# A change to a kernel

A Trainium2 kernel in Tile for eight cores. Each change is traced through the code before it is run; then its result is given, and at the end why.

## The inputs

From the reference program:

~~~python
kernel_name = 'mk_recurrent_d1_jaxref_r4_7fe1a6'
~~~

The reference program's inputs, by name, type and shape, before any split over the cores:

~~~text
L0_attn_u: bfloat16 [8, 1024, 256]
L0_attn_in_proj_w: bfloat16 [1156, 256]
L0_attn_conv_w: bfloat16 [640, 4]
L0_attn_conv_b: bfloat16 [640]
L0_attn_dt_bias: bfloat16 [4]
L0_attn_A_log: bfloat16 [4]
L0_attn_D: bfloat16 [4]
L0_attn_rms_w: bfloat16 [512]
L0_attn_out_w: bfloat16 [256, 512]
L0_ffn_gate_w: bfloat16 [16, 256]
L0_ffn_w_gate: bfloat16 [16, 256, 128]
L0_ffn_w_up: bfloat16 [16, 256, 128]
L0_ffn_w_down: bfloat16 [16, 128, 256]
L0_ffn_ws_gate: bfloat16 [256, 128]
L0_ffn_ws_up: bfloat16 [256, 128]
L0_ffn_ws_down: bfloat16 [128, 256]
~~~

## The kernel

This version passes the check below.

~~~python
import concourse.bass as bass
import concourse.tile as tile
from concourse import mybir
from concourse.libnrt import (
    PhysicalAddress,
    get_dma_mask_from_physical,
    logical_to_physical_core_id,
)
AF = mybir.ActivationFunctionType
OP = mybir.AluOpType
BF = mybir.dt.bfloat16
F32 = mybir.dt.float32
I32 = mybir.dt.int32
U32 = mybir.dt.uint32
AX = mybir.AxisListType
ET = mybir.EngineType
L = 1024
H = 256
NH = 4
E = 16
NB = 31
PIECES = [(0, 2), (2, 4), (4, 6), (6, 8)]
def input_shard_spec():
    return {"L0_attn_u": (("core_a", "core_b", "hbm"), None, None)}
def kernel(tc, ins, outs):
    nc = tc.nc
    out = outs[0]
    u = ins["L0_attn_u"]
    V, S, G, T = nc.vector, nc.scalar, nc.gpsimd, nc.tensor
    order = mybir.DependencyInfo(mybir.DependencyClass.NoSync, mybir.DependencyReason.DATA)
    def after(inst, dep):
        tc.add_manual_dep(inst.ins, dep.ins.name, order, reason="engine order")
    with (
        tc.tile_pool(name="const", bufs=1) as cp,
        tc.tile_pool(name="work", bufs=2) as wp,
        tc.tile_pool(name="xp", bufs=3) as xp,
        tc.tile_pool(name="rp", bufs=1) as rp,
        tc.tile_pool(name="ps", bufs=6, space=bass.MemoryType.PSUM) as pp,
        tc.tile_pool(name="pst", bufs=2, space=bass.MemoryType.PSUM) as pt,
        tc.manual_schedule(),
    ):
        def mm():
            return pp.tile([128, 512], F32, name="mm")
        def tpb():
            return pt.tile([128, 1024], BF, name="tpb")
        def shared_slot(name, n):
            return rp.tile([128, n], BF, name=name)[:]
        wi = ins["L0_attn_in_proj_w"]
        x = cp.tile([128, 8, H], BF, name="x")
        small = cp.tile([20, H], BF, name="small")
        cw = cp.tile([128, 5, 4], BF, name="cw")
        hv = cp.tile([128, 3, NH], BF, name="hv")
        winp = shared_slot("r4b", 2304).rearrange("p (e h) -> p e h", h=H)
        cbT = cp.tile([128, 5], BF, name="cbT")
        ow = cp.tile([128, 2, 512], BF, name="ow")
        rmsw = cp.tile([128, 4], BF, name="rmsw")
        W = cp.tile([128, E + 1, 3, 256], BF, name="W")
        xs = nc.dram_tensor("xs", [NB * 128, H], BF)
        eo = nc.dram_tensor("eo", [NB * 128, H], BF)
        zz = cp.tile([128, H], BF, name="zz")
        V.memset(zz[:].bitcast(U32), 0)
        for c in range(0, 8, 2):
            (nc.sync, nc.scalar)[c // 2 % 2].dma_start(
                out=x[:, c : c + 2, :],
                in_=u[0, c * 128 : (c + 2) * 128, :].rearrange("(c p) h -> p c h", p=128),
            )
        nc.scalar.dma_start(out=small[0:16, :], in_=ins["L0_ffn_gate_w"][:, :])
        nc.sync.dma_start(out=small[16:20, :], in_=wi[1152:1156, :])
        nc.sync.dma_start(out=winp[:, 4:9, :], in_=wi[512:1152, :].rearrange("(e p) h -> p e h", p=128))
        nc.sync.dma_start(out=winp[:, 0:4, :], in_=wi[0:512, :].rearrange("(e p) h -> p e h", p=128))
        nc.sync.dma_start(out=cw[:], in_=ins["L0_attn_conv_w"][:, :].rearrange("(e p) k -> p e k", p=128))
        for i, nm in enumerate(("dt_bias", "A_log", "D")):
            nc.sync.dma_start(out=hv[:, i, :], in_=ins["L0_attn_" + nm][:].partition_broadcast(128))
        nc.sync.dma_start(out=xs[:, :].rearrange("(b p) h -> p b h", p=128), in_=zz[:, None, :].broadcast_to([128, NB, H]))
        nc.sync.dma_start(out=cbT[:], in_=ins["L0_attn_conv_b"][:].rearrange("(e p) -> p e", p=128))
        nc.sync.dma_start(out=rmsw[:], in_=ins["L0_attn_rms_w"][:].rearrange("(c p) -> p c", p=128))
        for i, sh in enumerate(("gate", "up")):
            nc.sync.dma_start(out=W[:, E, i], in_=ins["L0_ffn_ws_" + sh][:, :].rearrange("(p k) m -> p (k m)", k=2))
            nc.sync.dma_start(out=W[:, 0:E, i], in_=ins["L0_ffn_w_" + sh][:].rearrange("e (p k) m -> p e (k m)", k=2))
        nc.sync.dma_start(out=W[:, E, 2], in_=ins["L0_ffn_ws_down"][:, :])
        nc.sync.dma_start(out=W[:, 0:E, 2], in_=ins["L0_ffn_w_down"][:].rearrange("e p h -> p e h"))
        nc.sync.dma_start(out=ow[:], in_=ins["L0_attn_out_w"][:, :].rearrange("(o p) c -> p o c", p=128))
        ident = cp.tile([128, 128], BF, name="ident")
        tri = cp.tile([128, 128], BF, name="tri")
        ustr = cp.tile([128, 128], BF, name="ustr")
        slt = cp.tile([128, 128], BF, name="slt")
        ones = cp.tile([128, 128], BF, name="ones")
        nones = cp.tile([128, 128], BF, name="nones")
        V.memset(ones[:], 1.0)
        V.memset(nones[:], -1.0)
        m32 = cp.tile([128, 32], BF, name="m32")
        V.memset(m32[:], 0.0)
        hm = cp.tile([128, 8], F32, name="hm")
        V.memset(hm[:], -0.5)
        eps5 = cp.tile([128, 1], F32, name="eps5")
        V.memset(eps5[:], 1e-5)
        one16 = cp.tile([128, E], F32, name="one16")
        V.memset(one16[:], 1.0)
        R = cp.tile([128, 128], BF, name="R")
        V.memset(R[96:128, :], 0.0)
        ioe = cp.tile([128, E], F32, name="ioe")
        iob = cp.tile([1, 32], F32, name="iob")
        G.affine_select(out=ident[:], in_=ones[:], pattern=[[-1, 128]], compare_op=OP.is_equal, fill=0.0, base=0, channel_multiplier=1)
        for part in range(3):
            G.affine_select(out=m32[part * 32 : part * 32 + 32, :], in_=nones[part * 32 : part * 32 + 32, 0:32], pattern=[[-1, 32]], compare_op=OP.is_equal, fill=0.0, base=0, channel_multiplier=1)
        G.iota(ioe[:], pattern=[[1, E]], base=0, channel_multiplier=0, allow_small_or_imprecise_dtypes=True)
        G.affine_select(out=slt[:], in_=ones[:], pattern=[[1, 128]], compare_op=OP.is_gt, fill=0.0, base=0, channel_multiplier=-1)
        G.affine_select(out=tri[:], in_=ones[:], pattern=[[1, 128]], compare_op=OP.is_ge, fill=0.0, base=0, channel_multiplier=-1)
        G.affine_select(out=ustr[:], in_=ones[:], pattern=[[-1, 128]], compare_op=OP.is_gt, fill=0.0, base=0, channel_multiplier=1)
        maskn = shared_slot("r8b", 4096)
        G.tensor_copy(out=maskn.rearrange("p (a i) -> p a i", i=128), in_=m32[:, :, None].broadcast_to([128, 32, 128]))
        G.iota(iob[:], pattern=[[1, 32]], base=0, channel_multiplier=0, allow_small_or_imprecise_dtypes=True)
        pj = cp.tile([128, 5, L + 3], BF, name="pj")
        G.memset(pj[:, :, 0:3], 0.0)
        dg = cp.tile([128, 20, 128], BF, name="dg")
        G.affine_select(out=dg[:], in_=cw[:].rearrange("p e k -> p (e k)")[:, :, None].broadcast_to([128, 20, 128]), pattern=[[0, 20], [-1, 128]], compare_op=OP.is_equal, fill=0.0, base=0, channel_multiplier=1)
        DI = cp.tile([128, NH, 128], BF, name="DI")
        G.affine_select(out=DI[:], in_=hv[:, 2, :, None].broadcast_to([128, NH, 128]), pattern=[[0, NH], [-1, 128]], compare_op=OP.is_equal, fill=0.0, base=0, channel_multiplier=1)
        CT0 = cp.tile([128, L], BF, name="CT0")
        G.memset(CT0[64:128, :], 0.0)
        BwZ, Ss = [], []
        for i in range(2):
            BwZ.append(cp.tile([128, NH, 128], BF, name=f"BwZ{i}"))
            G.memset(BwZ[i][:, :, 0:64], 0.0)
        for i in range(7):
            Ss.append(cp.tile([128, NH, 128], BF, name=f"S{i}"))
        st = cp.tile([128, 8, 6], F32, name="st")
        mv = cp.tile([128, 8, 2], F32, name="mv")
        rstd = cp.tile([128, 8], F32, name="rstd")
        nmean = cp.tile([128, 8], F32, name="nmean")
        xT = shared_slot("r4", 2048).rearrange("p (a b) -> p a b", a=2)
        xn = shared_slot("r4c", 2048).rearrange("p (c h) -> p c h", h=H)
        xnT = cp.tile([128, 2, L], BF, name="xnT")
        WT = cp.tile([128, 2, 1152], BF, name="WT")
        gdT = cp.tile([128, 2, 20], BF, name="gdT")
        for c in range(8):
            V.bn_stats(out=st[:, c, :], in_=x[:, c, :])
            V.bn_aggr(out=mv[:, c, :], in_=st[:, c, :])
        V.tensor_scalar(out=nmean[:], in0=mv[:, :, 0], scalar1=-1.0, scalar2=None, op0=OP.mult)
        S.activation(rstd[:, 0:1], eps5[:], AF.Sqrt)
        def transpose_tokens(src, dst, q, copy):
            ps = tpb()
            for hh in range(2):
                for c in range(4):
                    T.transpose(ps[:, (hh * 4 + c) * 128 : (hh * 4 + c + 1) * 128], src[:, q * 4 + c, hh::2], ident[:])
            copy(out=dst[:, :, q * 512 : (q + 1) * 512], in_=ps[:].rearrange("p (a b) -> p a b", a=2))
        transpose_tokens(x, xT, 0, S.copy)
        ps = tpb()
        for hh in range(2):
            T.transpose(ps[:, hh * 20 : hh * 20 + 20], small[:, hh::2], ident[0:20, 0:20])
        S.copy(out=gdT[:], in_=ps[:, 0:40].rearrange("p (a b) -> p a b", a=2))
        S.activation(rstd[:], mv[:, :, 1], AF.Sqrt, bias=eps5[:])
        transpose_tokens(x, xT, 1, S.copy)
        V.reciprocal(out=rstd[:], in_=rstd[:])
        for c in range(8):
            V.tensor_scalar(out=xn[:, c, :], in0=x[:, c, :], scalar1=nmean[:, c : c + 1], scalar2=rstd[:, c : c + 1], op0=OP.add, op1=OP.mult)
        def weights(e0, ne, copy):
            ps = tpb()
            for hh in range(2):
                for e in range(ne):
                    T.transpose(ps[:, (hh * ne + e) * 128 : (hh * ne + e + 1) * 128], winp[:, e0 + e, hh::2], ident[:])
            copy(out=WT[:, :, e0 * 128 : (e0 + ne) * 128], in_=ps[:, 0 : 256 * ne].rearrange("p (a b) -> p a b", a=2))
        weights(7, 2, S.copy)
        weights(4, 3, S.copy)
        sgps = mm()
        for hh in range(2):
            T.matmul(sgps[:, 0:16], lhsT=ones[:], rhs=gdT[:, hh, 0:16], start=(hh == 0), stop=(hh == 1))
        lps = mm()
        for c in range(8):
            for hh in range(2):
                T.matmul(lps[:, c * E : (c + 1) * E], lhsT=xT[:, hh, c * 128 : (c + 1) * 128], rhs=gdT[:, hh, 0:16], start=(hh == 0), stop=(hh == 1))
        lg = cp.tile([128, 8, E], F32, name="lg")
        V.tensor_tensor(out=lg[:], in0=sgps[:, None, 0:16].broadcast_to([128, 8, E]), in1=nmean[:, :, None].broadcast_to([128, 8, E]), op=OP.mult)
        V.tensor_tensor(out=lg[:], in0=lg[:], in1=lps[:, 0:128].rearrange("p (c e) -> p c e", c=8), op=OP.add)
        mx = cp.tile([128, 8, 8], F32, name="mx")
        ix = cp.tile([128, 8, 8], U32, name="ix")
        for c in range(8):
            V.max(out=mx[:, c, :], in_=lg[:, c, :])
        for c in range(8):
            V.max_index(out=ix[:, c, :], in_max=mx[:, c, :], in_values=lg[:, c, :])
        ixf = cp.tile([128, 8, 2], F32, name="ixf")
        V.tensor_copy(out=ixf[:], in_=ix[:, :, 0:2])
        oh = cp.tile([128, 2, 8, E], BF, name="oh")
        for k in range(2):
            V.tensor_tensor(out=oh[:, k], in0=ioe[:, None, :].broadcast_to([128, 8, E]), in1=ixf[:, :, k : k + 1].broadcast_to([128, 8, E]), op=OP.is_equal)
        msk = cp.tile([128, 8, E], BF, name="msk")
        V.tensor_tensor(out=msk[:], in0=oh[:, 0], in1=oh[:, 1], op=OP.add)
        transpose_tokens(xn, xnT, 0, S.copy)
        transpose_tokens(xn, xnT, 1, S.copy)
        dps = mm()
        for c in range(8):
            for hh in range(2):
                T.matmul(dps[:, c * NH : (c + 1) * NH], lhsT=xnT[:, hh, c * 128 : (c + 1) * 128], rhs=gdT[:, hh, 16:20], start=(hh == 0), stop=(hh == 1))
        dtr = cp.tile([128, 8, NH], F32, name="dtr")
        V.tensor_tensor(out=dtr[:], in0=dps[:, 0:32].rearrange("p (c h) -> p c h", c=8), in1=hv[:, None, 0, :].broadcast_to([128, 8, NH]), op=OP.add)
        sg = cp.tile([128, 8, 2], F32, name="sg")
        V.tensor_tensor(out=sg[:], in0=mx[:, :, 0:2], in1=rstd[:, :, None].broadcast_to([128, 8, 2]), op=OP.mult)
        V.tensor_scalar(out=sg[:], in0=sg[:], scalar1=-87.0, scalar2=None, op0=OP.max)
        def in_proj(e, q, copy):
            ps = mm()
            for hh in range(2):
                T.matmul(ps[:], lhsT=WT[:, hh, 512 + e * 128 : 640 + e * 128], rhs=xnT[:, hh, q * 512 : (q + 1) * 512], start=(hh == 0), stop=(hh == 1))
            copy(out=pj[:, e, 3 + q * 512 : 3 + (q + 1) * 512], in_=ps[:])
        rps = mm()
        nps = mm()
        def rank_matmuls():
            for c in range(8):
                T.matmul(nps[:, 0:E], lhsT=ones[:], rhs=msk[:, c, :], start=(c == 0), stop=(c == 7))
            T.matmul(rps[:, 0:128], lhsT=slt[:], rhs=msk[:].rearrange("p c e -> p (c e)"), start=True, stop=False, skip_group_check=True)
            for c in range(7):
                T.matmul(rps[:, (c + 1) * E : 128].rearrange("p (c e) -> p c e", e=E), lhsT=ones[:], rhs=msk[:, c : c + 1, :].broadcast_to([128, 7 - c, E]), start=False, stop=(c == 6), skip_group_check=True)
        S.activation(dtr[:], dtr[:], AF.Softplus)
        in_proj(4, 0, S.copy)
        rank_matmuls()
        nbi = cp.tile([128, E], I32, name="nbi")
        V.tensor_scalar(out=nbi[:], in0=nps[:, 0:E], scalar1=127.0, scalar2=None, op0=OP.add)
        V.tensor_single_scalar(out=nbi[:], in_=nbi[:], scalar=7, op=OP.arith_shift_right)
        nbf = cp.tile([128, E], F32, name="nbf")
        V.tensor_copy(out=nbf[:], in_=nbi[:])
        incl = cp.tile([128, E], F32, name="incl")
        V.tensor_tensor_scan(out=incl[:], data0=one16[:], data1=nbf[:], initial=0.0, op0=OP.mult, op1=OP.add)
        offs = cp.tile([128, E], F32, name="offs")
        V.tensor_tensor(out=offs[:], in0=incl[:], in1=nbf[:], op=OP.subtract)
        V.tensor_scalar(out=offs[:], in0=offs[:], scalar1=128.0, scalar2=None, op0=OP.mult)
        rk = cp.tile([128, 8, E], F32, name="rk")
        V.tensor_tensor(out=rk[:], in0=rps[:, 0:128].rearrange("p (c e) -> p c e", c=8), in1=offs[:, None, :].broadcast_to([128, 8, E]), op=OP.add)
        rk2 = cp.tile([128, 2, 8, E], F32, name="rk2")
        V.tensor_tensor(out=rk2[:], in0=oh[:], in1=rk[:, None].broadcast_to([128, 2, 8, E]), op=OP.mult)
        posf = cp.tile([128, 2, 8], F32, name="posf")
        V.reduce_sum(out=posf[:], in_=rk2[:], axis=AX.X)
        pos = cp.tile([128, 2, 8], I32, name="pos")
        V.tensor_copy(out=pos[:], in_=posf[:])
        for c in range(8):
            for k in range(2):
                i = G.indirect_dma_start(out=xs[:, :], out_offset=bass.IndirectOffsetOnAxis(ap=pos[:, k, c : c + 1], axis=0), in_=xn[:, c, :], in_offset=None)
                if c + k > 0:
                    tc.declare_no_dep(i.ins, group="sc", reason="distinct rows")
                tc.add_to_no_dep_group("sc", i.ins)
        in_proj(4, 1, S.copy)
        ea = cp.tile([128, NH], F32, name="ea")
        S.activation(ea[:], hv[:, 1, :], AF.Exp)
        S.activation(sg[:], sg[:], AF.Exp, scale=-1.0)
        dta = cp.tile([128, 8, NH], F32, name="dta")
        V.tensor_tensor(out=dta[:], in0=dtr[:], in1=ea[:, None, :].broadcast_to([128, 8, NH]), op=OP.mult)
        V.tensor_scalar(out=dta[:], in0=dta[:], scalar1=-1.0, scalar2=-110.0, op0=OP.mult, op1=OP.max)
        dap = cp.tile([128, 2, 3, 32], BF, name="dap")
        V.tensor_copy(out=dap[:, 0], in_=dta[:].rearrange("p c h -> p (c h)")[:, None, :].broadcast_to([128, 3, 32]))
        V.tensor_tensor(out=dap[:, 1], in0=dta[:].rearrange("p c h -> p (c h)")[:, None, :].broadcast_to([128, 3, 32]), in1=dap[:, 0], op=OP.subtract)
        for e in range(3):
            in_proj(e, 0, S.copy)
        ctp = mm()
        for part in range(2):
            T.matmul(ctp[0:96, 0:128], lhsT=dap[:, part].rearrange("p a b -> p (a b)"), rhs=tri[:], start=(part == 0), stop=(part == 1))
        cps = mm()
        for i, w in enumerate((ustr, ones)):
            for part in range(2):
                T.matmul(cps[:, i * 32 : (i + 1) * 32], lhsT=w[:], rhs=dap[:, part, 0], start=(part == 0), stop=(part == 1))
        r1 = cp.tile([96, 128], F32, name="r1")
        V.tensor_copy(out=R[0:96, :], in_=ctp[0:96, 0:128])
        V.tensor_tensor(out=r1[:], in0=ctp[0:96, 0:128], in1=R[0:96, :], op=OP.subtract)
        for p0 in (32, 64):
            V.tensor_copy(out=R[p0 : p0 + 32, :], in_=r1[p0 : p0 + 32, :])
        V.tensor_tensor(out=R[64:96, :], in0=r1[64:96, :], in1=R[64:96, :], op=OP.subtract)
        Rm = shared_slot("r8a", 4096)
        Lm = cp.tile([128, 8, NH, 128], BF, name="Lm")
        for q in range(4):
            V.tensor_tensor(out=Rm[:, q * 1024 : (q + 1) * 1024].rearrange("p (a i) -> p a i", i=128), in0=maskn[:, q * 1024 : (q + 1) * 1024].rearrange("p (a i) -> p a i", i=128), in1=R[:, None, :].broadcast_to([128, 8, 128]), op=OP.mult)
        dec = cp.tile([128, 2, 8, NH], F32, name="dec")
        S.activation(dec[:].rearrange("p a c h -> p (a c h)"), cps[:, 0:64], AF.Exp)
        ecT = cp.tile([32, 128], BF, name="ecT")
        S.activation(ecT[:], ctp[0:32, 0:128], AF.Exp)
        ecd = nc.dram_tensor("ecd", [32, 128], BF)
        nc.sync.dma_start(out=ecd[:, :], in_=ecT[:])
        ecb = cp.tile([128, 8, NH, 128], BF, name="ecb")
        nc.sync.dma_start(out=ecb[:].rearrange("p c h i -> p (c h i)"), in_=ecd[:, :].flatten().partition_broadcast(128))
        nbig = cp.tile([128, 128], BF, name="nbig")
        V.tensor_scalar(out=nbig[:], in0=ident[:], scalar1=-32768.0, scalar2=None, op0=OP.mult)
        cmp = cp.tile([1, 32, E], F32, name="cmp")
        V.tensor_tensor(out=cmp[:], in0=incl[0:1, None, :].broadcast_to([1, 32, E]), in1=iob[:, :, None].broadcast_to([1, 32, E]), op=OP.is_le)
        bxf = cp.tile([1, 32], F32, name="bxf")
        V.reduce_sum(out=bxf[:], in_=cmp[:], axis=AX.X)
        bx = cp.tile([1, 32], I32, name="bx")
        V.tensor_copy(out=bx[:], in_=bxf[:])
        weights(0, 4, S.copy)
        in_proj(3, 0, S.copy)
        for e in range(4):
            in_proj(e, 1, V.tensor_copy if e < 2 else S.copy)
        for c in range(8):
            ps = mm()
            T.matmul(ps[:], lhsT=nones[:], rhs=Rm[:, c * 512 : (c + 1) * 512], start=True, stop=False)
            T.matmul(ps[:], lhsT=R[:], rhs=maskn[:, c * 512 : (c + 1) * 512], start=False, stop=False)
            T.matmul(ps[:].rearrange("p (h i) -> p h i", h=NH), lhsT=nbig[:], rhs=ustr[:, None, :].broadcast_to([128, NH, 128]), start=False, stop=True)
            S.activation(Lm[:, c].rearrange("p h i -> p (h i)"), ps[:], AF.Exp)
        V.tensor_scalar(out=sg[:], in0=sg[:], scalar1=1.0, scalar2=None, op0=OP.add)
        V.reciprocal(out=sg[:], in_=sg[:])
        ssum = cp.tile([128, 8], F32, name="ssum")
        V.tensor_tensor(out=ssum[:], in0=sg[:, :, 0], in1=sg[:, :, 1], op=OP.add)
        V.tensor_scalar(out=ssum[:], in0=ssum[:], scalar1=1e-20, scalar2=None, op0=OP.add)
        V.reciprocal(out=ssum[:], in_=ssum[:])
        rw = cp.tile([128, 8, 2], F32, name="rw")
        V.tensor_tensor(out=rw[:], in0=sg[:], in1=ssum[:, :, None].broadcast_to([128, 8, 2]), op=OP.mult)
        V.tensor_scalar(out=rw[:], in0=rw[:], scalar1=2.5, scalar2=None, op0=OP.mult)
        zt = shared_slot("r8b", 4096).rearrange("p (h i) -> p h i", h=NH)
        xc = cp.tile([128, 5, L], BF, name="xc")
        ash = cp.tile([128, L], BF, name="ash")
        def conv(e, q):
            ps = mm()
            for k in range(4):
                T.matmul(ps[:], lhsT=dg[:, e * 4 + k, :], rhs=pj[:, e, q * 512 + k : q * 512 + k + 512], start=(k == 0), stop=(k == 3))
            S.activation(xc[:, e, q * 512 : (q + 1) * 512], ps[:], AF.Silu, bias=cbT[:, e : e + 1])
        def zproj(h, q):
            sl = slice(q * 512, (q + 1) * 512)
            ps = mm()
            for hh in range(2):
                T.matmul(ps[:], lhsT=WT[:, hh, h * 128 : (h + 1) * 128], rhs=xnT[:, hh, sl], start=(hh == 0), stop=(hh == 1))
            S.activation(zt[:, h, sl], ps[:], AF.Tanh, scale=0.5)
        def shared(q):
            sl = slice(q * 512, (q + 1) * 512)
            gu = (mm(), mm())
            for w in range(2):
                for hh in range(2):
                    T.matmul(gu[w][:], lhsT=W[:, E, w, hh * 128 : (hh + 1) * 128], rhs=xnT[:, hh, sl], start=(hh == 0), stop=(hh == 1))
            a = wp.tile([128, 512], BF, name="a")
            S.activation(a[:], gu[0][:], AF.Silu)
            V.tensor_tensor(out=ash[:, sl], in0=a[:], in1=gu[1][:], op=OP.mult)
        XB = cp.tile([128, 8, 5, 128], BF, name="XB")
        rr = cp.tile([128, 8], F32, name="rr")
        owT = cp.tile([128, 4, H], BF, name="owT")
        def state(c):
            sl = slice(c * 128, (c + 1) * 128)
            ps = tpb()
            for e in (4, 0, 1, 2, 3):
                T.transpose(ps[:, e * 128 : (e + 1) * 128], xc[:, e, sl], ident[:])
            cb = mm()
            T.matmul(cb[:, 0:128], lhsT=xc[:, 4, sl], rhs=CT0[:, sl], start=True, stop=True)
            V.tensor_copy(out=XB[:, c].rearrange("p a b -> p (a b)"), in_=ps[:, 0:640])
            if c < 7:
                bw = BwZ[c % 2]
                V.tensor_tensor(out=bw[:, :, 64:128], in0=XB[:, c, 4, None, 0:64].broadcast_to([128, NH, 64]), in1=dec[:, 0, c, :, None].broadcast_to([128, NH, 64]), op=OP.mult)
                sp = mm()
                for h in range(NH):
                    T.matmul(sp[:, h * 128 : (h + 1) * 128], lhsT=bw[:, h, :], rhs=XB[:, c, h, :], start=True, stop=True)
            CB = wp.tile([128, 128], BF, name="CB")
            S.copy(out=CB[:], in_=cb[:, 0:128])
            if c == 0:
                V.tensor_copy(out=Ss[c][:].rearrange("p a b -> p (a b)"), in_=sp[:])
            elif c < 7:
                for h in range(NH):
                    V.scalar_tensor_tensor(out=Ss[c][:, h, :], in0=Ss[c - 1][:, h, :], scalar=dec[:, 1, c, h : h + 1], in1=sp[:, h * 128 : (h + 1) * 128], op0=OP.mult, op1=OP.add)
            G.tensor_tensor(out=Lm[:, c], in0=Lm[:, c], in1=CB[:, None, :].broadcast_to([128, NH, 128]), op=OP.mult)
            if c > 0:
                G.tensor_tensor(out=ecb[:, c], in0=ecb[:, c], in1=xc[:, 4, None, sl].broadcast_to([128, NH, 128]), op=OP.mult)
        sos = {}
        def output_y(c):
            yp = mm()
            for h in range(NH):
                o = yp[:, h * 128 : (h + 1) * 128]
                T.matmul(o, lhsT=XB[:, c, h, :], rhs=DI[:, h, :], start=True, stop=False)
                T.matmul(o, lhsT=XB[:, c, h, :], rhs=Lm[:, c, h, :], start=False, stop=(c == 0))
                if c > 0:
                    T.matmul(o, lhsT=Ss[c - 1][:, h, :], rhs=ecb[:, c, h, :], start=False, stop=True)
            yg = wp.tile([128, NH, 128], BF, name="yg")
            V.scalar_tensor_tensor(out=yg[:], in0=zt[:, :, c * 128 : (c + 1) * 128], scalar=1.0, in1=yp[:].rearrange("p (h i) -> p h i", h=NH), op0=OP.add, op1=OP.mult)
            y2 = wp.tile([128, NH, 128], BF, name="y2")
            S.activation(y2[:].rearrange("p h i -> p (h i)"), yp[:], AF.Square)
            return yg, y2
        def output_s(c, yg, y2):
            so = mm()
            for h in range(NH):
                T.matmul(so[:, H : H + 1], lhsT=y2[:, h, :], rhs=ones[:, 0:1], start=(h == 0), stop=(h == 3))
            for h in range(NH):
                T.matmul(so[:, 0:H], lhsT=yg[:, h, :], rhs=owT[:, h, :], start=(h == 0), stop=(h == 3))
            V.tensor_scalar(out=rr[:, c : c + 1], in0=so[:, H : H + 1], scalar1=4.0 / 512, scalar2=4e-5, op0=OP.mult, op1=OP.add)
            S.copy(out=s_all[:, c, :], in_=so[:, 0:H])
        def rms(a, b):
            G.tensor_tensor(out=rr[:, a:b], in0=rr[:, a:b], in1=hm[:, a:b], op=OP.pow)
        _, regs = nc.values_load_multi_w_load_instructions(bx[0:1, 0:NB], engines=[ET.PE], min_val=0, max_val=E, skip_runtime_bounds_check_because="a count over 16 experts")
        NG = 8
        xbs, xts, ams = {}, {}, {}
        def blocks(g):
            return range(4 * g, min(4 * g + 4, NB))
        def ex_load(g):
            n = len(blocks(g))
            xbs[g] = xp.tile([128, 4, H], BF, name="xb")
            nc.sync.dma_start(out=xbs[g][:, 0:n, :], in_=xs[g * 512 : g * 512 + n * 128, :].rearrange("(b p) h -> p b h", p=128))
        def ex_transpose(g):
            n = len(blocks(g))
            tp = tpb()
            for hh in range(2):
                for b in range(n):
                    T.transpose(tp[:, (hh * 4 + b) * 128 : (hh * 4 + b + 1) * 128], xbs[g][:, b, hh::2], ident[:])
            xts[g] = wp.tile([128, 2, 4, 128], BF, name="xt")
            V.tensor_copy(out=xts[g][:, :, 0:n, :], in_=tp[:].rearrange("p (a b i) -> p a b i", a=2, b=4)[:, :, 0:n, :])
        def ex_up(g):
            n = len(blocks(g))
            gu = (mm(), mm())
            for w in range(2):
                for b in range(n):
                    for hh in range(2):
                        T.matmul(gu[w][:, b * 128 : (b + 1) * 128], lhsT=W[:, bass.ds(regs[4 * g + b], 1), w, hh * 128 : (hh + 1) * 128].rearrange("p o m -> p (o m)"), rhs=xts[g][:, hh, b, :], start=(hh == 0), stop=(hh == 1))
            a = wp.tile([128, 512], BF, name="a")
            S.activation(a[:, 0 : n * 128], gu[0][:, 0 : n * 128], AF.Silu)
            ams[g] = wp.tile([128, 512], BF, name="am")
            V.tensor_tensor(out=ams[g][:, 0 : n * 128], in0=a[:, 0 : n * 128], in1=gu[1][:, 0 : n * 128], op=OP.mult)
        def ex_down(g):
            n = len(blocks(g))
            eob = xp.tile([128, 4, H], BF, name="eob")
            for b in range(0, n, 2):
                m = min(2, n - b)
                o = mm()
                for j in range(m):
                    T.matmul(o[:, j * H : (j + 1) * H], lhsT=ams[g][:, (b + j) * 128 : (b + j + 1) * 128], rhs=W[:, bass.ds(regs[4 * g + b + j], 1), 2, :].rearrange("p o m -> p (o m)"), start=True, stop=True)
                S.copy(out=eob[:, b : b + m, :].rearrange("p a b -> p (a b)"), in_=o[:, 0 : m * H])
            nc.sync.dma_start(out=eo[g * 512 : g * 512 + n * 128, :].rearrange("(b p) h -> p b h", p=128), in_=eob[:, 0:n, :])
        for e in (4, 0, 1, 2, 3):
            conv(e, 0)
        nc.sync.dma_start(out=CT0[0:64, 0:512], in_=xc[64:128, 4, 0:512])
        for e in (4, 0, 1, 2, 3):
            conv(e, 1)
        nc.sync.dma_start(out=CT0[0:64, 512:1024], in_=xc[64:128, 4, 512:1024])
        for h in range(NH):
            zproj(h, 0)
        state(0)
        for h in range(NH):
            zproj(h, 1)
        state(1)
        for g in range(3):
            ex_load(g)
        ex_transpose(0)
        for g in range(NG):
            if g + 1 < NG:
                ex_transpose(g + 1)
            if g + 3 < NG:
                ex_load(g + 3)
            ex_up(g)
            if g + 2 < 8:
                state(g + 2)
            elif g == 6:
                shared(0)
            else:
                shared(1)
            ex_down(g)
        dw = shared_slot("r4b", 2304)[:, 0:2048].rearrange("p (a i) -> p a i", i=128)
        G.affine_select(out=dw, in_=rw[:].rearrange("p c k -> p (c k)")[:, :, None].broadcast_to([128, 16, 128]), pattern=[[0, 16], [-1, 128]], compare_op=OP.is_equal, fill=0.0, base=0, channel_multiplier=1)
        s_all = shared_slot("r4c", 2048).rearrange("p (c h) -> p c h", h=H)
        ps = tpb()
        for ct in range(4):
            for o in range(2):
                T.transpose(ps[:, (ct * 2 + o) * 128 : (ct * 2 + o + 1) * 128], ow[:, o, ct * 128 : (ct + 1) * 128], ident[:])
        V.tensor_tensor(out=owT[:], in0=ps[:].rearrange("p (a b) -> p a b", a=4), in1=rmsw[:, :, None].broadcast_to([128, 4, H]), op=OP.mult)
        mineall = shared_slot("r4", 2048).rearrange("p (c h) -> p c h", h=H)
        ye = shared_slot("r8a", 4096).rearrange("p (c k h) -> p c k h", c=8, k=2)
        def gather(c):
            for k in range(2):
                G.indirect_dma_start(out=ye[:, c, k, :], out_offset=None, in_=eo[:, :], in_offset=bass.IndirectOffsetOnAxis(ap=pos[:, k, c : c + 1], axis=0))
        def combine(c):
            f = mm()
            T.matmul(f[:, 0:H], lhsT=ash[:, c * 128 : (c + 1) * 128], rhs=W[:, E, 2, :], start=True, stop=False)
            T.matmul(f[:, 0:H], lhsT=dw[:, 2 * c, :], rhs=ye[:, c, 0, :], start=False, stop=False)
            T.matmul(f[:, 0:H], lhsT=dw[:, 2 * c + 1, :], rhs=ye[:, c, 1, :], start=False, stop=True)
            gg = wp.tile([128, H], BF, name="gg")
            S.activation(gg[:], f[:, 0:H], AF.Silu)
            V.scalar_tensor_tensor(out=gg[:], in0=gg[:], scalar=rr[:, c : c + 1], in1=s_all[:, c, :], op0=OP.mult, op1=OP.mult)
            V.tensor_tensor(out=mineall[:, c, :], in0=gg[:], in1=x[:, c, :], op=OP.add)
        everys = [cp.tile([128, 7, (b - a) * H], BF, name=f"every{i}") for i, (a, b) in enumerate(PIECES)]
        with tc.collective(replica_groups=[list(range(8))], shared_outs=[p[:] for p in everys], sems=len(PIECES)) as cc:
            def send(i):
                a, b = PIECES[i]
                every = everys[i]
                mine = mineall[:, a:b, :]
                for arm in tc.SwitchCoreId([ET.Pool, ET.SP], n=128):
                    lg0 = arm.logical
                    base = lg0 - lg0 % 8
                    phys = [logical_to_physical_core_id(base + r, arm.node_id_4, trn_type="TRN2") for r in range(8)]
                    masks = [get_dma_mask_from_physical(phys[r], phys[0]) for r in range(8)]
                    if lg0 % 8 == 0:
                        if i == 0:
                            cc.wait_entry_barrier(synchronizes=[p[:] for p in everys])
                        cc.wait_inc(cc.sems[i], sum(bin(m).count("1") for m in masks[1:]), acquire=[every[:]])
                        nc.sync.dma_start(out=out[0, a * 128 : b * 128, :].rearrange("(c p) h -> p c h", p=128), in_=mine)
                        for r in range(1, 8):
                            nc.sync.dma_start(out=out[r, a * 128 : b * 128, :].rearrange("(c p) h -> p c h", p=128), in_=every[:, r - 1, :].rearrange("p (c h) -> p c h", h=H))
                    else:
                        pa = PhysicalAddress.from_phys(phys[0])
                        cc.remote_dma(every[:, lg0 % 8 - 1, :], mine.rearrange("p c h -> p (c h)"), remote_sem=cc.sems[i], pid=pa.pnc, routing_id=pa.rid, dma_engine_mask=masks[lg0 % 8])
            yy = output_y(0)
            for c in range(1, 4):
                nxt = output_y(c)
                output_s(c - 1, *yy)
                yy = nxt
            gather(0)
            gather(1)
            for c in range(4, 8):
                nxt = output_y(c)
                output_s(c - 1, *yy)
                yy = nxt
                if c == 4:
                    rms(0, 4)
                gather(c - 2)
                combine(c - 4)
                if c == 6:
                    send(0)
            output_s(7, *yy)
            gather(6)
            rms(4, 8)
            combine(4)
            send(1)
            gather(7)
            combine(5)
            combine(6)
            send(2)
            combine(7)
            send(3)
~~~

## The check

Each version is built for the chip and then run in the instruction-level simulator with its race detector on. The run must end, and the outputs must be finite and agree with the reference within bounds. A version can fail by a data race, a semaphore race, a deadlock, NaN or inf, wrong values, a read of memory that it has not written, or a refusal by the build. The simulator fills memory that was never written with NaN and refuses most reads of bytes that still belong to an earlier tile. Tile gives a tile its slot at its first write; tiles of one tag take their slots in the order in which the code first writes them, while other ready work may be reordered; a deadlock over slots is found when the kernel is built.

## Change 1, to the kernel above

~~~diff
--- before.py
+++ after.py
@@ -19,7 +19,7 @@
 NH = 4
 E = 16
 NB = 31
-PIECES = [(0, 2), (2, 4), (4, 6), (6, 8)]
+PIECES = [(0, 2), (2, 4), (4, 6), (6, 7), (7, 8)]
 def input_shard_spec():
     return {"L0_attn_u": (("core_a", "core_b", "hbm"), None, None)}
 def kernel(tc, ins, outs):
@@ -57,21 +57,25 @@
         W = cp.tile([128, E + 1, 3, 256], BF, name="W")
         xs = nc.dram_tensor("xs", [NB * 128, H], BF)
         eo = nc.dram_tensor("eo", [NB * 128, H], BF)
-        zz = cp.tile([128, H], BF, name="zz")
-        V.memset(zz[:].bitcast(U32), 0)
+        Lm = cp.tile([128, 8, NH, 128], BF, name="Lm")
+        zz = Lm[:].rearrange("p c h i -> p (c h i)")
+        ones = cp.tile([128, 128], BF, name="ones")
+        V.memset(ones[:], 1.0)
+        V.memset(zz.bitcast(U32), 0)
         for c in range(0, 8, 2):
             (nc.sync, nc.scalar)[c // 2 % 2].dma_start(
                 out=x[:, c : c + 2, :],
                 in_=u[0, c * 128 : (c + 2) * 128, :].rearrange("(c p) h -> p c h", p=128),
             )
-        nc.scalar.dma_start(out=small[0:16, :], in_=ins["L0_ffn_gate_w"][:, :])
+        nc.sync.dma_start(out=small[0:16, :], in_=ins["L0_ffn_gate_w"][:, :])
         nc.sync.dma_start(out=small[16:20, :], in_=wi[1152:1156, :])
         nc.sync.dma_start(out=winp[:, 4:9, :], in_=wi[512:1152, :].rearrange("(e p) h -> p e h", p=128))
         nc.sync.dma_start(out=winp[:, 0:4, :], in_=wi[0:512, :].rearrange("(e p) h -> p e h", p=128))
         nc.sync.dma_start(out=cw[:], in_=ins["L0_attn_conv_w"][:, :].rearrange("(e p) k -> p e k", p=128))
         for i, nm in enumerate(("dt_bias", "A_log", "D")):
             nc.sync.dma_start(out=hv[:, i, :], in_=ins["L0_attn_" + nm][:].partition_broadcast(128))
-        nc.sync.dma_start(out=xs[:, :].rearrange("(b p) h -> p b h", p=128), in_=zz[:, None, :].broadcast_to([128, NB, H]))
+        for a, n in ((0, 16), (16, 15)):
+            nc.sync.dma_start(out=xs[a * 128 : (a + n) * 128, :].rearrange("(p b) h -> p (b h)", p=128), in_=zz[:, 0 : n * H])
         nc.sync.dma_start(out=cbT[:], in_=ins["L0_attn_conv_b"][:].rearrange("(e p) -> p e", p=128))
         nc.sync.dma_start(out=rmsw[:], in_=ins["L0_attn_rms_w"][:].rearrange("(c p) -> p c", p=128))
         for i, sh in enumerate(("gate", "up")):
@@ -84,31 +88,23 @@
         tri = cp.tile([128, 128], BF, name="tri")
         ustr = cp.tile([128, 128], BF, name="ustr")
         slt = cp.tile([128, 128], BF, name="slt")
-        ones = cp.tile([128, 128], BF, name="ones")
-        nones = cp.tile([128, 128], BF, name="nones")
-        V.memset(ones[:], 1.0)
-        V.memset(nones[:], -1.0)
-        m32 = cp.tile([128, 32], BF, name="m32")
-        V.memset(m32[:], 0.0)
         hm = cp.tile([128, 8], F32, name="hm")
         V.memset(hm[:], -0.5)
         eps5 = cp.tile([128, 1], F32, name="eps5")
         V.memset(eps5[:], 1e-5)
         one16 = cp.tile([128, E], F32, name="one16")
         V.memset(one16[:], 1.0)
-        R = cp.tile([128, 128], BF, name="R")
-        V.memset(R[96:128, :], 0.0)
+        zf = cp.tile([128, 128], F32, name="zf")
+        V.memset(zf[:], 0.0)
+        cmask = cp.tile([128, 128], F32, name="cmask")
         ioe = cp.tile([128, E], F32, name="ioe")
         iob = cp.tile([1, 32], F32, name="iob")
         G.affine_select(out=ident[:], in_=ones[:], pattern=[[-1, 128]], compare_op=OP.is_equal, fill=0.0, base=0, channel_multiplier=1)
-        for part in range(3):
-            G.affine_select(out=m32[part * 32 : part * 32 + 32, :], in_=nones[part * 32 : part * 32 + 32, 0:32], pattern=[[-1, 32]], compare_op=OP.is_equal, fill=0.0, base=0, channel_multiplier=1)
         G.iota(ioe[:], pattern=[[1, E]], base=0, channel_multiplier=0, allow_small_or_imprecise_dtypes=True)
         G.affine_select(out=slt[:], in_=ones[:], pattern=[[1, 128]], compare_op=OP.is_gt, fill=0.0, base=0, channel_multiplier=-1)
         G.affine_select(out=tri[:], in_=ones[:], pattern=[[1, 128]], compare_op=OP.is_ge, fill=0.0, base=0, channel_multiplier=-1)
         G.affine_select(out=ustr[:], in_=ones[:], pattern=[[-1, 128]], compare_op=OP.is_gt, fill=0.0, base=0, channel_multiplier=1)
-        maskn = shared_slot("r8b", 4096)
-        G.tensor_copy(out=maskn.rearrange("p (a i) -> p a i", i=128), in_=m32[:, :, None].broadcast_to([128, 32, 128]))
+        G.affine_select(out=cmask[:], in_=zf[:], pattern=[[1, 128]], compare_op=OP.is_ge, fill=-30000.0, base=0, channel_multiplier=-1)
         G.iota(iob[:], pattern=[[1, 32]], base=0, channel_multiplier=0, allow_small_or_imprecise_dtypes=True)
         pj = cp.tile([128, 5, L + 3], BF, name="pj")
         G.memset(pj[:, :, 0:3], 0.0)
@@ -133,9 +129,11 @@
         xnT = cp.tile([128, 2, L], BF, name="xnT")
         WT = cp.tile([128, 2, 1152], BF, name="WT")
         gdT = cp.tile([128, 2, 20], BF, name="gdT")
-        for c in range(8):
-            V.bn_stats(out=st[:, c, :], in_=x[:, c, :])
-            V.bn_aggr(out=mv[:, c, :], in_=st[:, c, :])
+        for c in range(9):
+            if c < 8:
+                V.bn_stats(out=st[:, c, :], in_=x[:, c, :])
+            if c > 0:
+                V.bn_aggr(out=mv[:, c - 1, :], in_=st[:, c - 1, :])
         V.tensor_scalar(out=nmean[:], in0=mv[:, :, 0], scalar1=-1.0, scalar2=None, op0=OP.mult)
         S.activation(rstd[:, 0:1], eps5[:], AF.Sqrt)
         def transpose_tokens(src, dst, q, copy):
@@ -149,8 +147,8 @@
         for hh in range(2):
             T.transpose(ps[:, hh * 20 : hh * 20 + 20], small[:, hh::2], ident[0:20, 0:20])
         S.copy(out=gdT[:], in_=ps[:, 0:40].rearrange("p (a b) -> p a b", a=2))
+        transpose_tokens(x, xT, 1, S.copy)
         S.activation(rstd[:], mv[:, :, 1], AF.Sqrt, bias=eps5[:])
-        transpose_tokens(x, xT, 1, S.copy)
         V.reciprocal(out=rstd[:], in_=rstd[:])
         for c in range(8):
             V.tensor_scalar(out=xn[:, c, :], in0=x[:, c, :], scalar1=nmean[:, c : c + 1], scalar2=rstd[:, c : c + 1], op0=OP.add, op1=OP.mult)
@@ -243,54 +241,52 @@
         dta = cp.tile([128, 8, NH], F32, name="dta")
         V.tensor_tensor(out=dta[:], in0=dtr[:], in1=ea[:, None, :].broadcast_to([128, 8, NH]), op=OP.mult)
         V.tensor_scalar(out=dta[:], in0=dta[:], scalar1=-1.0, scalar2=-110.0, op0=OP.mult, op1=OP.max)
-        dap = cp.tile([128, 2, 3, 32], BF, name="dap")
-        V.tensor_copy(out=dap[:, 0], in_=dta[:].rearrange("p c h -> p (c h)")[:, None, :].broadcast_to([128, 3, 32]))
-        V.tensor_tensor(out=dap[:, 1], in0=dta[:].rearrange("p c h -> p (c h)")[:, None, :].broadcast_to([128, 3, 32]), in1=dap[:, 0], op=OP.subtract)
-        for e in range(3):
+        dap = cp.tile([128, 2, 32], BF, name="dap")
+        V.tensor_copy(out=dap[:, 0], in_=dta[:].rearrange("p c h -> p (c h)"))
+        V.tensor_tensor(out=dap[:, 1], in0=dta[:].rearrange("p c h -> p (c h)"), in1=dap[:, 0], op=OP.subtract)
+        for e in range(2):
             in_proj(e, 0, S.copy)
         ctp = mm()
         for part in range(2):
-            T.matmul(ctp[0:96, 0:128], lhsT=dap[:, part].rearrange("p a b -> p (a b)"), rhs=tri[:], start=(part == 0), stop=(part == 1))
+            T.matmul(ctp[0:32, 0:128], lhsT=dap[:, part], rhs=tri[:], start=(part == 0), stop=(part == 1))
         cps = mm()
-        for i, w in enumerate((ustr, ones)):
+        for i, w in enumerate((ustr, ones, tri)):
             for part in range(2):
-                T.matmul(cps[:, i * 32 : (i + 1) * 32], lhsT=w[:], rhs=dap[:, part, 0], start=(part == 0), stop=(part == 1))
-        r1 = cp.tile([96, 128], F32, name="r1")
-        V.tensor_copy(out=R[0:96, :], in_=ctp[0:96, 0:128])
-        V.tensor_tensor(out=r1[:], in0=ctp[0:96, 0:128], in1=R[0:96, :], op=OP.subtract)
-        for p0 in (32, 64):
-            V.tensor_copy(out=R[p0 : p0 + 32, :], in_=r1[p0 : p0 + 32, :])
-        V.tensor_tensor(out=R[64:96, :], in0=r1[64:96, :], in1=R[64:96, :], op=OP.subtract)
-        Rm = shared_slot("r8a", 4096)
-        Lm = cp.tile([128, 8, NH, 128], BF, name="Lm")
-        for q in range(4):
-            V.tensor_tensor(out=Rm[:, q * 1024 : (q + 1) * 1024].rearrange("p (a i) -> p a i", i=128), in0=maskn[:, q * 1024 : (q + 1) * 1024].rearrange("p (a i) -> p a i", i=128), in1=R[:, None, :].broadcast_to([128, 8, 128]), op=OP.mult)
+                T.matmul(cps[:, i * 32 : (i + 1) * 32], lhsT=w[:], rhs=dap[:, part], start=(part == 0), stop=(part == 1))
+        cumT = cp.tile([32, 128], F32, name="cumT")
+        V.tensor_copy(out=cumT[:], in_=ctp[0:32, 0:128])
+        cumj = cp.tile([128, 32], F32, name="cumj")
+        V.tensor_copy(out=cumj[:], in_=cps[:, 64:96])
         dec = cp.tile([128, 2, 8, NH], F32, name="dec")
         S.activation(dec[:].rearrange("p a c h -> p (a c h)"), cps[:, 0:64], AF.Exp)
         ecT = cp.tile([32, 128], BF, name="ecT")
         S.activation(ecT[:], ctp[0:32, 0:128], AF.Exp)
+        cumd = nc.dram_tensor("cumd", [32, 128], F32)
+        nc.sync.dma_start(out=cumd[:, :], in_=cumT[:])
         ecd = nc.dram_tensor("ecd", [32, 128], BF)
         nc.sync.dma_start(out=ecd[:, :], in_=ecT[:])
+        r16 = rp.tile([128, 4096], F32, name="r16")
+        cumb = r16[:].rearrange("p (a i) -> p a i", i=128)
+        for q in range(2):
+            nc.sync.dma_start(out=r16[:, q * 2048 : (q + 1) * 2048], in_=cumd[q * 16 : (q + 1) * 16, :].flatten().partition_broadcast(128))
         ecb = cp.tile([128, 8, NH, 128], BF, name="ecb")
         nc.sync.dma_start(out=ecb[:].rearrange("p c h i -> p (c h i)"), in_=ecd[:, :].flatten().partition_broadcast(128))
-        nbig = cp.tile([128, 128], BF, name="nbig")
-        V.tensor_scalar(out=nbig[:], in0=ident[:], scalar1=-32768.0, scalar2=None, op0=OP.mult)
         cmp = cp.tile([1, 32, E], F32, name="cmp")
         V.tensor_tensor(out=cmp[:], in0=incl[0:1, None, :].broadcast_to([1, 32, E]), in1=iob[:, :, None].broadcast_to([1, 32, E]), op=OP.is_le)
         bxf = cp.tile([1, 32], F32, name="bxf")
         V.reduce_sum(out=bxf[:], in_=cmp[:], axis=AX.X)
         bx = cp.tile([1, 32], I32, name="bx")
         V.tensor_copy(out=bx[:], in_=bxf[:])
+        for e in range(2, 4):
+            in_proj(e, 0, V.tensor_copy)
+        for e in range(4):
+            in_proj(e, 1, S.copy if e % 2 else V.tensor_copy)
         weights(0, 4, S.copy)
-        in_proj(3, 0, S.copy)
-        for e in range(4):
-            in_proj(e, 1, V.tensor_copy if e < 2 else S.copy)
-        for c in range(8):
-            ps = mm()
-            T.matmul(ps[:], lhsT=nones[:], rhs=Rm[:, c * 512 : (c + 1) * 512], start=True, stop=False)
-            T.matmul(ps[:], lhsT=R[:], rhs=maskn[:, c * 512 : (c + 1) * 512], start=False, stop=False)
-            T.matmul(ps[:].rearrange("p (h i) -> p h i", h=NH), lhsT=nbig[:], rhs=ustr[:, None, :].broadcast_to([128, NH, 128]), start=False, stop=True)
-            S.activation(Lm[:, c].rearrange("p h i -> p (h i)"), ps[:], AF.Exp)
+        def segments(c):
+            for h in range(NH):
+                a = c * NH + h
+                V.scalar_tensor_tensor(out=cumb[:, a, :], in0=cumb[:, a, :], scalar=cumj[:, a : a + 1], in1=cmask[:], op0=OP.subtract, op1=OP.min)
+            S.activation(Lm[:, c].rearrange("p h i -> p (h i)"), r16[:, c * 512 : (c + 1) * 512], AF.Exp)
         V.tensor_scalar(out=sg[:], in0=sg[:], scalar1=1.0, scalar2=None, op0=OP.add)
         V.reciprocal(out=sg[:], in_=sg[:])
         ssum = cp.tile([128, 8], F32, name="ssum")
@@ -300,7 +296,6 @@
         rw = cp.tile([128, 8, 2], F32, name="rw")
         V.tensor_tensor(out=rw[:], in0=sg[:], in1=ssum[:, :, None].broadcast_to([128, 8, 2]), op=OP.mult)
         V.tensor_scalar(out=rw[:], in0=rw[:], scalar1=2.5, scalar2=None, op0=OP.mult)
-        zt = shared_slot("r8b", 4096).rearrange("p (h i) -> p h i", h=NH)
         xc = cp.tile([128, 5, L], BF, name="xc")
         ash = cp.tile([128, L], BF, name="ash")
         def conv(e, q):
@@ -313,7 +308,7 @@
             ps = mm()
             for hh in range(2):
                 T.matmul(ps[:], lhsT=WT[:, hh, h * 128 : (h + 1) * 128], rhs=xnT[:, hh, sl], start=(hh == 0), stop=(hh == 1))
-            S.activation(zt[:, h, sl], ps[:], AF.Tanh, scale=0.5)
+            S.activation(zy[0][:, h, sl], ps[:], AF.Tanh, scale=0.5)
         def shared(q):
             sl = slice(q * 512, (q + 1) * 512)
             gu = (mm(), mm())
@@ -326,41 +321,43 @@
         XB = cp.tile([128, 8, 5, 128], BF, name="XB")
         rr = cp.tile([128, 8], F32, name="rr")
         owT = cp.tile([128, 4, H], BF, name="owT")
-        def state(c):
+        def state_a(c):
             sl = slice(c * 128, (c + 1) * 128)
             ps = tpb()
             for e in (4, 0, 1, 2, 3):
                 T.transpose(ps[:, e * 128 : (e + 1) * 128], xc[:, e, sl], ident[:])
             cb = mm()
             T.matmul(cb[:, 0:128], lhsT=xc[:, 4, sl], rhs=CT0[:, sl], start=True, stop=True)
-            V.tensor_copy(out=XB[:, c].rearrange("p a b -> p (a b)"), in_=ps[:, 0:640])
+            (V.tensor_copy if c < 4 else S.copy)(out=XB[:, c].rearrange("p a b -> p (a b)"), in_=ps[:, 0:640])
             if c < 7:
-                bw = BwZ[c % 2]
-                V.tensor_tensor(out=bw[:, :, 64:128], in0=XB[:, c, 4, None, 0:64].broadcast_to([128, NH, 64]), in1=dec[:, 0, c, :, None].broadcast_to([128, NH, 64]), op=OP.mult)
+                V.tensor_tensor(out=BwZ[c % 2][:, :, 64:128], in0=XB[:, c, 4, None, 0:64].broadcast_to([128, NH, 64]), in1=dec[:, 0, c, :, None].broadcast_to([128, NH, 64]), op=OP.mult)
+            CB = wp.tile([128, 128], BF, name="CB")
+            S.copy(out=CB[:], in_=cb[:, 0:128])
+            return CB
+        def state_b(c, CB):
+            sl = slice(c * 128, (c + 1) * 128)
+            if c < 7:
                 sp = mm()
                 for h in range(NH):
-                    T.matmul(sp[:, h * 128 : (h + 1) * 128], lhsT=bw[:, h, :], rhs=XB[:, c, h, :], start=True, stop=True)
-            CB = wp.tile([128, 128], BF, name="CB")
-            S.copy(out=CB[:], in_=cb[:, 0:128])
-            if c == 0:
-                V.tensor_copy(out=Ss[c][:].rearrange("p a b -> p (a b)"), in_=sp[:])
-            elif c < 7:
-                for h in range(NH):
-                    V.scalar_tensor_tensor(out=Ss[c][:, h, :], in0=Ss[c - 1][:, h, :], scalar=dec[:, 1, c, h : h + 1], in1=sp[:, h * 128 : (h + 1) * 128], op0=OP.mult, op1=OP.add)
-            G.tensor_tensor(out=Lm[:, c], in0=Lm[:, c], in1=CB[:, None, :].broadcast_to([128, NH, 128]), op=OP.mult)
+                    T.matmul(sp[:, h * 128 : (h + 1) * 128], lhsT=BwZ[c % 2][:, h, :], rhs=XB[:, c, h, :], start=True, stop=True)
+                if c == 0:
+                    V.tensor_copy(out=Ss[c][:].rearrange("p a b -> p (a b)"), in_=sp[:])
+                else:
+                    for h in range(NH):
+                        V.scalar_tensor_tensor(out=Ss[c][:, h, :], in0=Ss[c - 1][:, h, :], scalar=dec[:, 1, c, h : h + 1], in1=sp[:, h * 128 : (h + 1) * 128], op0=OP.mult, op1=OP.add)
+            V.tensor_tensor(out=Lm[:, c], in0=Lm[:, c], in1=CB[:, None, :].broadcast_to([128, NH, 128]), op=OP.mult)
+            G.tensor_tensor(out=Lm[:, c], in0=Lm[:, c], in1=DI[:], op=OP.add)
             if c > 0:
                 G.tensor_tensor(out=ecb[:, c], in0=ecb[:, c], in1=xc[:, 4, None, sl].broadcast_to([128, NH, 128]), op=OP.mult)
-        sos = {}
         def output_y(c):
             yp = mm()
             for h in range(NH):
                 o = yp[:, h * 128 : (h + 1) * 128]
-                T.matmul(o, lhsT=XB[:, c, h, :], rhs=DI[:, h, :], start=True, stop=False)
-                T.matmul(o, lhsT=XB[:, c, h, :], rhs=Lm[:, c, h, :], start=False, stop=(c == 0))
+                T.matmul(o, lhsT=XB[:, c, h, :], rhs=Lm[:, c, h, :], start=True, stop=(c == 0))
                 if c > 0:
                     T.matmul(o, lhsT=Ss[c - 1][:, h, :], rhs=ecb[:, c, h, :], start=False, stop=True)
             yg = wp.tile([128, NH, 128], BF, name="yg")
-            V.scalar_tensor_tensor(out=yg[:], in0=zt[:, :, c * 128 : (c + 1) * 128], scalar=1.0, in1=yp[:].rearrange("p (h i) -> p h i", h=NH), op0=OP.add, op1=OP.mult)
+            V.scalar_tensor_tensor(out=yg[:], in0=zy[0][:, :, c * 128 : (c + 1) * 128], scalar=1.0, in1=yp[:].rearrange("p (h i) -> p h i", h=NH), op0=OP.add, op1=OP.mult)
             y2 = wp.tile([128, NH, 128], BF, name="y2")
             S.activation(y2[:].rearrange("p h i -> p (h i)"), yp[:], AF.Square)
             return yg, y2
@@ -412,20 +409,32 @@
                     T.matmul(o[:, j * H : (j + 1) * H], lhsT=ams[g][:, (b + j) * 128 : (b + j + 1) * 128], rhs=W[:, bass.ds(regs[4 * g + b + j], 1), 2, :].rearrange("p o m -> p (o m)"), start=True, stop=True)
                 S.copy(out=eob[:, b : b + m, :].rearrange("p a b -> p (a b)"), in_=o[:, 0 : m * H])
             nc.sync.dma_start(out=eo[g * 512 : g * 512 + n * 128, :].rearrange("(b p) h -> p b h", p=128), in_=eob[:, 0:n, :])
+        zy = []
         for e in (4, 0, 1, 2, 3):
             conv(e, 0)
         nc.sync.dma_start(out=CT0[0:64, 0:512], in_=xc[64:128, 4, 0:512])
         for e in (4, 0, 1, 2, 3):
             conv(e, 1)
         nc.sync.dma_start(out=CT0[0:64, 512:1024], in_=xc[64:128, 4, 512:1024])
+        for g in range(3):
+            ex_load(g)
+        cbs = {}
+        cbs[0] = state_a(0)
+        cbs[1] = state_a(1)
+        for c in range(8):
+            segments(c)
+        state_b(0, cbs[0])
+        r16 = rp.tile([128, 4096], F32, name="r16")
+        zy.append(r16[:, 0:2048].bitcast(BF).rearrange("p (h i) -> p h i", h=NH))
+        ye = r16[:, 2048:4096].bitcast(BF).rearrange("p (c k h) -> p c k h", c=8, k=2)
         for h in range(NH):
             zproj(h, 0)
-        state(0)
+        cbs[2] = state_a(2)
+        state_b(1, cbs[1])
         for h in range(NH):
             zproj(h, 1)
-        state(1)
-        for g in range(3):
-            ex_load(g)
+        cbs[3] = state_a(3)
+        state_b(2, cbs[2])
         ex_transpose(0)
         for g in range(NG):
             if g + 1 < NG:
@@ -433,13 +442,13 @@
             if g + 3 < NG:
                 ex_load(g + 3)
             ex_up(g)
-            if g + 2 < 8:
-                state(g + 2)
-            elif g == 6:
-                shared(0)
-            else:
-                shared(1)
+            if g < 4:
+                cbs[g + 4] = state_a(g + 4)
+            if g < 5:
+                state_b(g + 3, cbs[g + 3])
             ex_down(g)
+        shared(0)
+        shared(1)
         dw = shared_slot("r4b", 2304)[:, 0:2048].rearrange("p (a i) -> p a i", i=128)
         G.affine_select(out=dw, in_=rw[:].rearrange("p c k -> p (c k)")[:, :, None].broadcast_to([128, 16, 128]), pattern=[[0, 16], [-1, 128]], compare_op=OP.is_equal, fill=0.0, base=0, channel_multiplier=1)
         s_all = shared_slot("r4c", 2048).rearrange("p (c h) -> p c h", h=H)
@@ -449,7 +458,6 @@
                 T.transpose(ps[:, (ct * 2 + o) * 128 : (ct * 2 + o + 1) * 128], ow[:, o, ct * 128 : (ct + 1) * 128], ident[:])
         V.tensor_tensor(out=owT[:], in0=ps[:].rearrange("p (a b) -> p a b", a=4), in1=rmsw[:, :, None].broadcast_to([128, 4, H]), op=OP.mult)
         mineall = shared_slot("r4", 2048).rearrange("p (c h) -> p c h", h=H)
-        ye = shared_slot("r8a", 4096).rearrange("p (c k h) -> p c k h", c=8, k=2)
         def gather(c):
             for k in range(2):
                 G.indirect_dma_start(out=ye[:, c, k, :], out_offset=None, in_=eo[:, :], in_offset=bass.IndirectOffsetOnAxis(ap=pos[:, k, c : c + 1], axis=0))
@@ -484,30 +492,26 @@
                         pa = PhysicalAddress.from_phys(phys[0])
                         cc.remote_dma(every[:, lg0 % 8 - 1, :], mine.rearrange("p c h -> p (c h)"), remote_sem=cc.sems[i], pid=pa.pnc, routing_id=pa.rid, dma_engine_mask=masks[lg0 % 8])
             yy = output_y(0)
-            for c in range(1, 4):
-                nxt = output_y(c)
-                output_s(c - 1, *yy)
-                yy = nxt
             gather(0)
-            gather(1)
-            for c in range(4, 8):
+            for c in range(1, 8):
                 nxt = output_y(c)
                 output_s(c - 1, *yy)
                 yy = nxt
                 if c == 4:
                     rms(0, 4)
-                gather(c - 2)
-                combine(c - 4)
-                if c == 6:
+                gather(c)
+                if c >= 5:
+                    combine(c - 5)
+                if c == 7:
                     send(0)
             output_s(7, *yy)
-            gather(6)
             rms(4, 8)
+            combine(3)
+            send(1)
             combine(4)
-            send(1)
-            gather(7)
             combine(5)
+            send(2)
             combine(6)
-            send(2)
+            send(3)
             combine(7)
-            send(3)
+            send(4)
~~~

### Trace

1. Hunks in order.
 - `PIECES` grows to five; this sets `everys`, `sems=len(PIECES)` and `send`.
 - `zz` becomes a view of `Lm`, and `ones` moves up. The gate load moves to the sync queue. The zeroing of `xs` splits into two DMAs.
 - `nones`, `m32`, `R` and `maskn` go; `zf` and `cmask` (F32) arrive.
 - bn_stats/bn_aggr are skewed, and the Sqrt moves after a transpose.
 - `dap` shrinks to [128,2,32]; `ctp` has 32 rows; `cps` gains columns 64:96; `cumT`, `cumj`, `cumd` and `r16` (16 KiB) replace `r1`, `Rm` and `nbig`.
 - `in_proj` calls are reordered. `segments` replaces the three-matmul decay.
 - `state` splits into `state_a`/`state_b`, and `DI` is added into `Lm`.
 - `zy` and `ye` live in a second `r16` tile.
 - The expert loop and the tail are reordered, with five sends.

2. Space. `r8a` and `r8b` (8192 bytes each) leave and `r16` (16384) enters, so these cancel. Const in bytes per partition: inputs through `W` 32928, `Lm` 8192, masks and small constants 2624, `pj` 10272, `dg` 5120, `DI`/`CT0`/`BwZ`/`Ss` 12288, statistics 320, `xnT`/`WT`/`gdT` 8800, routing 3968, decay with `ecb` and `cmp` 11936, `ssum`/`rw` 96, `xc`/`ash`/`XB`/`rr`/`owT` 24608, `everys` 28672. That makes 149824. The `rp` pool adds 29184, `wp` 13824 and `xp` 12288, for 205120. The Trainium skill's SBUF page gives about 208 KiB usable. It fits with about 7,700 left.

3. Does `xs` get zeroed everywhere? The pairs are (0,16) and (16,15). The first covers rows 0..2047, 16 rows per partition, 4096 elements, exactly the width of `zz`. The second covers rows 2048..3967 with 3840 elements. Together they reach 31*128 = 3968. `V.memset(zz.bitcast(U32), 0)` writes the whole view first. The later Exp write to `Lm` is a tracked write after a read of the same tile, so it waits for both DMAs.

4. Do removed names survive? `nones`, `maskn`, `m32`, `R`, `Rm`, `nbig`, `zt`, `bw` and `sos` have no remaining reader. `ones` is set before `ident` reads it. Skewed statistics: trip 0 does stats 0; trip 4 does stats 4 and aggr 3; trip 8 does aggr 7 only. All eight are covered before `nmean`.

5. Is the decay formula the same? Old: `Rm` is minus delta times R, times minus one, giving cum_i. `R` against `maskn` gives minus cum_j. `nbig` with `ustr` penalises j > i. New: `ctp[a,i]` sums `dap` over k <= i, because `tri` keeps i-k >= 0. `cps[:, 64:96]` with lhsT `tri` gives cum on partition j. The vector op forms (cum_i - cum_j) min `cmask`. `cmask` keeps 0 where i - p >= 0, else -30000. For i >= j the difference is non-positive and stays; the floor -110*128 = -14080 lies above -30000. For i < j the result is -30000, whose exponential is 0. No inf can arise, since the cap holds before the Exp.

6. Layout of `cumb`: `dap` columns follow (c h), so row a = c*4+h. The q loop loads 16 rows * 128 = 2048 columns twice, filling 4096. For c=0 `segments` touches a=0..3 and columns 0:512; for c=7, a=28..31 and 3584:4096. `cumT` is written by V before its DMA to `cumd`, which precedes the broadcast. The operands are F32 in SBUF starting at partition 0, so the different-quadrant hazard of the VectorE page is not created. The in-place output coincides exactly with `in0`.

7. `cps` and `ctp` banks: three column groups of `cps` are opened and closed one after another, so a later clear of the accumulate bits interrupts no open group. V copies and S exponentials read those banks on two engines; Tile serialises a same-bank pair.

8. `in_proj` coverage: e=4 for both q earlier; e=0,1 q=0; e=2,3 q=0 by V; e=0..3 q=1. All ten halves exist before `conv`. `weights(0, 4, S.copy)` still comes before `zproj` reads `WT[:, :, 0:512]`.

9. Can CB's two slots deadlock? Written order: a(0), a(1), b(0), a(2), b(1), a(3), b(2). Then g=0: a(4), b(3); g=1: a(5), b(4); g=2: a(6), b(5); g=3: a(7), b(6); g=4: b(7). Slot 0's third owner a(2) follows b(0), its last reader. a(4) follows b(2), and a(7) follows b(5) at g=2. No tile waits on a later instruction. `BwZ[c % 2]` follows the same pattern: a(2) rewrites buffer 0 after b(0)'s matmuls, and columns 0:64 stay zero.

10. PSUM slots: `cb` is released by the S copy inside `state_a`; `sp` by V within `state_b`. `tpb` tiles are freed by their copy, on S for c >= 4, which may read PSUM. At most a few of six banks are held.

11. Second `r16`: with one buffer, its first write is `zproj(0,0)`, after all eight `segments`. Is `segments` affected by rebinding the name? It reads `r16` at call time, and every call precedes the new tile. Its old accessors (two DMAs, V, S) are all earlier in every queue. `zy` takes 2048 F32 columns = 4096 bf16 = 4*1024. `ye` takes the other 4096 = 8*2*256. They are disjoint, and `zproj` for both q and all h fills `zy` before `output_y`. `zy = []` is bound and appended before the first call.

12. `DI` merging: `state_b` multiplies `Lm` by `CB` on V, then G adds `DI`. `output_y` starts each head with the `Lm` matmul, start=True, stop when c is 0. XB*(DI+Lm) equals the old sum, with one extra bf16 rounding on the diagonal, small beside the existing bf16 rounding. Both GpSimd inputs are in SBUF. All eight b(c) run by g=4.

13. Tail: at c=1 `output_s(0)` and gather(1) run; at c=4 `output_s(3)`, then `rms(0,4)`; at c=5 combine(0); at c=7 combine(2) and send(0). Then `output_s(7)`, `rms(4,8)`, combine(3), send(1). combine(4) and (5) precede send(2), combine(6) precedes send(3), combine(7) precedes send(4). Each piece's chunks are combined first. `gather` follows all `eo` stores from `ex_down`. `shared(0)` and `shared(1)` fill `ash` before any combine.

14. Pieces (6,7) and (7,8): `every` is [128,7,256]. The send source flattens to 256, and the output view has c=1. Each piece has its own semaphore and one wait, so no wait shares increments. The internals of `cc` are not printed.

15. Weighing: no fault was found in shapes, ordering, coverage or space. The riskiest new access is the second `r16` tile written by `zproj` over the `cumb` bytes; it is closed by the single slot plus all `segments(c)` calls preceding `r16 = rp.tile(...)`. Residual doubt lies in the fifth semaphore and the extra rounding. The forecast is a pass.

Verdict before the run: it passes the check (chance of passing: 85 in 100).

### Result

The version passed the check.

## Why change 1 passed

A near version read memory that it had not written, or went out of bounds:

~~~text
concourse.bass_interp.WorkerFailure: Worker process crashed during simulation: 1 (exit code 1), 2 (exit code 1), 3 (exit code 1), 4 (exit code 1), 5 (exit code 1), 6 (exit code 1), 7 (exit code 1), 8 (exit code 1)
Worker 1 raised RuntimeError: Attempt to read data for sbuf tensor Lm_123 (id: 15) accessed memory that's uninitialized
(The other workers' errors are in this exception's `raised`, and on stderr.)
~~~

From that version to this one:

~~~diff
--- before.py
+++ after.py
@@ -60,4 +60,7 @@
         Lm = cp.tile([128, 8, NH, 128], BF, name="Lm")
         zz = Lm[:].rearrange("p c h i -> p (c h i)")
+        ones = cp.tile([128, 128], BF, name="ones")
+        V.memset(ones[:], 1.0)
+        V.memset(zz.bitcast(U32), 0)
         for c in range(0, 8, 2):
             (nc.sync, nc.scalar)[c // 2 % 2].dma_start(
@@ -86,7 +89,4 @@
         ustr = cp.tile([128, 128], BF, name="ustr")
         slt = cp.tile([128, 128], BF, name="slt")
-        ones = cp.tile([128, 128], BF, name="ones")
-        V.memset(ones[:], 1.0)
-        V.memset(zz.bitcast(U32), 0)
         hm = cp.tile([128, 8], F32, name="hm")
         V.memset(hm[:], -0.5)
~~~

The likeliest break is the zeroing of `xs`. The new `zz` is a view of `Lm`, and two DMAs with `in_=zz[:, 0 : n * H]` read it. `V.memset(zz.bitcast(U32), 0)` keeps this right: it stands three lines below the view, ahead of both DMAs, and covers all 8*4*128 = 4096 elements. The DMAs read 4096 and 3840 of them per partition.

In the near version the same memset stood after `slt`, so the code wrote it later than those DMAs. Dependencies follow code order, so the DMAs had no earlier writer to wait for. The memset became a write after their read. The message reports a read of `Lm_123` as "uninitialized" on worker 1; all eight workers crashed, but the errors of the other seven are not printed. It names no instruction, but the two `zz` DMAs must be the readers, since they are the only accesses of `Lm` written before the old memset, which fills the whole tile. The `ones` lines moved too, but their readers come after both positions.

The deciding rule is that a tile which the core fills itself must be written earlier in the code than the first DMA that reads it; the message and the code give it. In the kernel before the change, `zz` was its own tile with its memset beside its creation. The simulator pass says nothing about timing or results on a chip (not run).

The trace in hindsight. The forecast was right. Step 3 decided it: "`V.memset(zz.bitcast(U32), 0)` writes the whole view first". It closes the very fault the near version had, though step 15 ranks the second `r16` tile as riskier.

Step 9 has one false phrase: "Slot 0's third owner a(2)". With two slots, CB tiles 0, 2, 4, 6 use slot 0, so a(2) is its second owner. The order drawn from it stands.

The byte sums in step 2 recount to 205120, with about 7,700 left. Step 10's "a few of six banks" is an estimate, and step 14 rests on unprinted `cc` internals. The pass settles the doubts about the fifth semaphore and the extra rounding for this check.

To carry over. When a separate zero tile is replaced by a view of a later-used tile, check that the fill stands in the code before the first DMA that reads the view, and covers every element read.
